# A change to a kernel

A Trainium2 kernel in raw Bass. Each change is traced through the code before it is run; then its result is given, and at the end why.

## The inputs

From the reference program:

~~~python
kernel_name = 'mk_gnn_preln_d4_gnn_r32_7e4ca6'
~~~

The reference program's inputs, by name, type and shape:

~~~text
x: float32 [3125, 256]
src: int32 [53125]
dst: int32 [53125]
edge_type_8: int32 [53125]
edge_weight: float32 [53125]
L0_gnn_w_self: float32 [256, 256]
L0_gnn_w_neigh: float32 [256, 256]
L1_gnn_W1: float32 [256, 128]
L1_gnn_b1: float32 [128]
L1_gnn_W2: float32 [128, 256]
L1_gnn_b2: float32 [256]
L2_gnn_W: float32 [256, 256]
L2_gnn_b: float32 [256]
L3_gnn_W0: float32 [8, 256, 256]
L3_gnn_b0: float32 [256]
L3_gnn_W1: float32 [8, 256, 256]
L3_gnn_b1: float32 [256]
~~~

## The kernel

This version passes the check below. Parts that the changes do not touch are left out, as marked.

~~~python
from contextlib import ExitStack
import numpy as np
import concourse.bass as bass
from concourse import mybir
F32 = mybir.dt.float32
BF16 = mybir.dt.bfloat16
I32 = mybir.dt.int32
U32 = mybir.dt.uint32
ALU = mybir.AluOpType
ACT = mybir.ActivationFunctionType
AXX = mybir.AxisListType.X
P = 128
# ... lines 13 to 25 left out
def build_gnn(nc, x, src, dst, edge_type, edge_weight, w_self, w_neigh, gcn_w1, gcn_b1, gcn_w2,
              gcn_b2, hop_w, hop_b, rel_w0, rel_b0, rel_w1, rel_b1, out):
    N, D = x.shape
    E = src.shape[0]
# ... lines 30 to 34 left out
    CHUNKS = -(-E // P)
    QUAD = 4
    QUADS = CHUNKS // QUAD
    VISITS = QUADS + TILES - 1
    KB = D // P
    BUCKETS = TILES + 1
    QP, QB = 104, 4
    F = QB * P
# ... lines 43 to 45 left out
    BLOCKS = CHUNKS // STAGE
    ROUNDS = CHUNKS // GRING
    BOUNDS = P - 1
    TSHIFT = 7
    assert QP * QB == CHUNKS and CHUNKS % GRING == 0 and GRING == 2 * STAGE
    assert D == 256 and HID == P and E < CHUNKS * P and 1 << TSHIFT == P
    LOADED = [(lo, min(lo + 8, TILES - 1)) for lo in range(0, TILES - 1, 8)] + [(TILES - 1, TILES)]
    NORMED = LOADED[:-2] + [(LOADED[-2][0], TILES)]
    TAIL = E - (CHUNKS - 1) * P
    BCK = TILES + 1
    SLOTS = P * TILES * BCK
    HALF = 13
    PARTS = ((0, HALF), (HALF, TILES))
    HALVES = 2 * TILES
    RECS = 3
    BANKS = 3
    GROUPS = [[list(range(a, min(a + 2, hi))) for a in range(lo, hi, 2)] for lo, hi in PARTS]
    PER_TILE = sum(len(g) for g in GROUPS)
    def groups_until(h):
        return (h // 2) * PER_TILE + (h % 2) * len(GROUPS[0])
    def evicted_by(at):
        return at % 2, at // 2 + 1
    DENSE = ["gcn1", "gcn2", "hop1", "hop2"]
    WIDTH = {"gcn1": HID, "gcn2": HID, "hop1": D, "hop2": D, "rel1": D, "rel2": D}
    BEFORE = {"gcn1": "sage", "gcn2": "gcn1", "hop1": "gcn2", "hop2": "hop1"}
    RELS = ["rel1", "rel2"]
    with ExitStack() as ctx:
        def sb(name, shape, dt=F32):
            return ctx.enter_context(nc.sbuf_tensor(name, shape, dt))
        def psum(name, shape):
            return ctx.enter_context(nc.psum_tensor(name, shape, F32))
        def sem(name):
            return ctx.enter_context(nc.semaphore(name))
        def dram(name, shape):
# ... lines 80 to 86 stand in the diff
        h_sb = sb("h_sb", [P, TILES, D + 1])
        t_sb = sb("t_sb", [P, TILES * D])
        gathered = sb("gathered", [P, GRING * D])
        stream = sb("stream", [P, 2, TILES * P])
# ... lines 91 to 96 stand in the diff
        pos_u = sb("pos_u", [P, CHUNKS], U32)
        idx_rel = sb("idx_rel", [P, CHUNKS], U32)
        stage_idx = sb("stage_idx", [P, STAGE], U32)
        stage_rec = sb("stage_rec", [P, STAGE * 4])
        tails = sb("tails", [P, QB, TILES])
        bounds = sb("bounds", [P, TILES + 1], I32)
        degc = sb("degc", [P, TILES])
        dinv = sb("dinv", [P, TILES, 2])
        hdinv = sb("hdinv", [P, TILES])
        ident = sb("ident", [P, P])
        lower = sb("lower", [P, P])
        ones = sb("ones", [P, P])
        eps = sb("eps", [P, 1])
        wself_t = sb("wself_t", [P, KB, D])
        wneigh_t = sb("wneigh_t", [P, KB, D])
        hopw_t = sb("hopw_t", [P, KB, D])
        w1_sb = sb("w1_sb", [P, KB, HID])
        w2_sb = sb("w2_sb", [P, D])
        relw = sb("relw", [P, KB, REL, D])
        y_sb = sb("y_sb", [P, REL, D])
        b1_sb = sb("b1_sb", [P, HID])
        b2_sb = sb("b2_sb", [P, D])
        hopb_sb = sb("hopb_sb", [P, D])
        relb_sb = sb("relb_sb", [P, 2, D])
        post = sb("post", [P, D + 4])
        turned = sb("turned", [P, 2 * KB, P])
        normed = sb("normed", [P, 2, D])
        normed_t = sb("normed_t", [P, KB, P])
        small = sb("small", [P, 2, 24])
        bnst = sb("bnst", [P, 6])
# ... lines 127 to 130 left out
        drops = sb("drops", [P, 8])
        flag = sb("flag", [P, 1], I32)
# ... lines 133 to 138 left out
        place = gathered[0:QP, 9 * F:10 * F]
        stays = gathered[0:QP, 10 * F:11 * F]
        rank, carried, beyond, over = (gathered[0:QP, 11 * F + k * P:11 * F + (k + 1) * P] for k in range(4))
        spill, limit = (gathered[0:QP, 12 * F + k * P:12 * F + (k + 1) * P] for k in range(2))
        drop = gathered[0:QP, 13 * F:14 * F]
# ... lines 144 to 152 left out
        empty = relw_flat[:, 0:TILES * BCK * 4]
# ... lines 154 to 169 left out
        tile_f, mask, pos = (scratch(CHUNKS) for _ in range(3))
        tile_i = scratch(CHUNKS).bitcast(I32)
        sort_pos = scratch(CHUNKS).bitcast(U32)
        scans = scratch(2 * (256 + CHUNKS))
        scan = [scans[:, k * (256 + CHUNKS):(k + 1) * (256 + CHUNKS)] for k in range(2)]
        tot, base, totals = (scratch(32)[:, 0:BUCKETS] for _ in range(3))
        ends = [scratch(32 + BUCKETS) for _ in range(2)]
        agg = [psum("agg0", [P, 512]), psum("agg1", [P, 512])]
# ... lines 178 to 193 left out
        s_const = sem("constants_made")
        s_prep = sem("prep_dve_steps")
# ... lines 196 to 206 left out
        s_place = sem("places_ready")
        s_place_t = sem("places_turned")
        s_pos = sem("positions_ready")
        s_prefill = sem("buckets_emptied")
# ... lines 211 to 227 left out
        s_drops = sem("drops_counted")
        s_dropmm = sem("drops_summed")
        s_flag = sem("flag_ready")
# ... lines 231 to 269 left out
        S = {}
# ... lines 271 to 303 left out
        def sums(n, t):
            at = 0 if n in ("sage", "sage2") else TILES * (DENSE.index(n) + 1)
            return agg[(at + t) % 2]
# ... lines 307 to 352 left out
            group(lo, 0, first=True)
            with eng.If(lo + 1 < hi):
                with eng.Fori(lo + 1, hi, 2) as q:
                    group(q, 1)
                    group(q + 1, 0)
            with eng.If(((hi + lo) & 1) > 0):
                group(hi, 1)
        def relation_rows(n, t):
            last = TILES - (4 if n == "hop2" else 2)
            if isinstance(t, int) and t >= last:
                rows = gathered[:, (t - last) * REL * D:(t - last + 1) * REL * D]
                return rows.rearrange("p (r d) -> p r d", d=D), False
            return y_sb, True
        def irregular(eng):
            return eng.value_load(flag[0:1, 0:1], min_val=0, max_val=CHUNKS * P)
        def dense(of, t, part):
            lo, hi = PARTS[part]
            return of[t * P:(t + 1) * P, lo * P:hi * P]
        def half(t, part):
            lo, hi = PARTS[part]
            return stream[:, t % 2, lo * P:hi * P]
        @block.sync
        def _(sp):
            def load_x(done):
                for k, (lo, hi) in enumerate(LOADED[:-1]):
                    sp.dma_start(x_sb[:, lo * D:hi * D].rearrange("p (t d) -> p t d", d=D),
                                 x[lo * P:hi * P].rearrange("(t p) d -> p t d", p=P)).then_inc(done, 16)
            def load_last(done):
                sp.dma_start(x_sb[0:LAST, (TILES - 1) * D:TILES * D], x[(TILES - 1) * P:N]).then_inc(done, 16)
            load_x(s_x)
# ... lines 383 to 389 stand in the diff
                             w.rearrange("(m p) i -> p m i", p=P)).then_inc(s_w, 16)
            sp.dma_start(w1_sb[:], gcn_w1.rearrange("(k p) o -> p k o", p=P)).then_inc(s_w, 16)
            sp.dma_start(w2_sb[:], gcn_w2).then_inc(s_w, 16)
# ... lines 393 to 399 stand in the diff
                    last = sp.value_load(bounds[BOUNDS:P, i + 1:i + 2], min_val=0, max_val=QUADS - 1)
                    sp.wait_ge(scat_landed, last + 1)
                    sp.sem_inc(s_passed, 1)
                    if i >= RECS:
                        sp.wait_ge(dw_ready, 2 * (i - RECS) + 2)
                    sp.dma_start(recs[:, i % RECS, :, :], bucketed[:, i * BCK:(i + 1) * BCK, :]
                                 ).then_inc(s_rec[i % RECS], 16)
                if i >= 1:
                    t = i - 1
                    for part in range(2):
                        for at in range(groups_until(2 * t + part + 1))[-2:]:
                            who, done = evicted_by(at)
                            sp.wait_ge(evicted[who], done)
                        sp.dma_start(dense(w_dram, t, part), half(t, part)).then_inc(w_stored[t % 2][part], 16)
                        lo, hi = PARTS[part]
                        sp.dma_start(dense(c_dram, t, part), c_block[:, lo * P:hi * P]).then_inc(c_stored[part], 16)
            def load_relations(w, b, s):
                for j in range(2):
                    sp.dma_start(relb_sb[:, j, :], b.partition_broadcast(P)).then_inc(s, 16)
                for k in range(KB):
                    sp.dma_start(relw[:, k, :, :], w[:, k * P:(k + 1) * P, :].rearrange("r p o -> p r o")
                                 ).then_inc(s, 16)
            sp.wait_ge(s_flag, 1)
            with sp.If(irregular(sp) > 0):
                for part in range(2):
                    sp.wait_ge(c_stored[part], 16 * TILES)
                    for k in range(2):
                        sp.wait_ge(w_stored[k][part], 16 * ((TILES + 1 - k) // 2))
                sp.wait_ge(g_clear, 1)
                load_x(g_x)
                load_last(g_x)
                sp.wait_ge(s_sorted, 16 * CHUNKS)
# ... lines 432 to 445 left out
                    at = TILES * (k + 1) + t
                    for part in range(2):
                        if n == "gcn1":
                            sp.wait_ge(c_stored[part], 16 * (t + 1))
                        if at - 2 < TILES:
                            sp.wait_ge(w_stored[at % 2][part], 16 * ((at - 2) // 2 + 1))
                        sp.wait_ge((half_free, sum_ready)[part], at - 1)
                        sp.dma_start(half(at, part), dense(of, t, part)).then_inc(s_stream[at % 2][part], 16)
                if n == "gcn1":
                    load_relations(rel_w0, rel_b0, s_wrel[0])
            for pi, n in enumerate(RELS):
                if n == "rel1":
                    for g in range(REL // 2):
                        sp.wait_ge(pair_stored[g], 16 * TILES + 1)
                    load_relations(rel_w1, rel_b1, s_wrel[1])
                for q in range(QUADS):
                    sp.wait_ge(s_scat[q % GQ], (q // GQ + (pi + 1) * ROUNDS + 1) * (16 * QUAD))
                    sp.sem_inc(quad_landed, 1)
            sp.wait_ge(s_out, 16 * TILES)
        @block.gpsimd
        def _(pool):
            nc.gpsimd.memset(flat_i[:, 0:QB * P], 0).then_inc(s_fill, 1)
            nc.gpsimd.memset(flat_i[:, QB * P:2 * QB * P], int(PAD_DST)).then_inc(s_fill, 1)
            nc.gpsimd.memset(flat_i[:, 2 * QB * P:3 * QB * P], 0).then_inc(s_fill, 1)
            nc.gpsimd.memset(flat_w, 0.0).then_inc(s_fill, 1)
            nc.gpsimd.memset(flat_next, int(PAD_DST)).then_inc(s_fill, 1)
            nc.gpsimd.memset(x_sb[:, (TILES - 1) * D:TILES * D], 0.0).then_inc(s_fill, 1)
            pool.wait_ge(s_fill, 6)
            pool.sem_inc(s_pad, 1)
            nc.gpsimd.iota(iota[:], pattern=[[1, P]], base=0, channel_multiplier=0,
# ... lines 476 to 481 stand in the diff
            nc.gpsimd.affine_select(out=ident[:], in_=ident[:], compare_op=ALU.not_equal, fill=1.0,
                                    base=0, pattern=[[-1, P]], channel_multiplier=1).then_inc(s_const, 1)
            nc.gpsimd.affine_select(out=lower[:], in_=lower[:], compare_op=ALU.is_ge, fill=1.0,
                                    base=0, pattern=[[-1, P]], channel_multiplier=1).then_inc(s_const, 1)
            nc.gpsimd.memset(ones[:], 1.0).then_inc(s_const, 1)
            nc.gpsimd.memset(eps[:], LN_EPS).then_inc(s_const, 1)
            nc.gpsimd.memset(empty, -1.0).then_inc(s_empty, 1)
            nc.gpsimd.memset(h_sb[:, :, D:D + 1], 1.0).then_inc(s_const, 1)
            pool.wait_ge(s_prefill, 16)
            for q in range(QUADS):
                for k in range(QUAD):
                    c = q * QUAD + k
                    if c % QP == 0:
                        pool.wait_ge(s_edgef, c // QP + 1)
                        pool.wait_ge(s_pos, c // QP + 1)
                    if k == 0 and q >= GQ:
                        pool.wait_ge(s_scat[q % GQ], (q // GQ) * 16 * QUAD)
                    rows = P if c < CHUNKS - 1 else TAIL
                    pool.indirect_dma_start(
                        recs_dram, bass.IndirectOffsetOnAxis(ap=pos_u[0:rows, c:c + 1], axis=0),
                        edges[0:rows, c, :], None).then_inc(s_scat[q % GQ], 16)
                if q >= 2:
                    pool.wait_ge(s_scat[(q - 2) % GQ], ((q - 2) // GQ + 1) * 16 * QUAD)
                    pool.sem_inc(scat_landed, 1)
            for q in range(QUADS - 2, QUADS):
                pool.wait_ge(s_scat[q % GQ], (q // GQ + 1) * 16 * QUAD)
                pool.sem_inc(scat_landed, 1)
            pool.wait_ge(s_flag, 1)
            with pool.If(irregular(pool) > 0):
                pool.wait_ge(s_sort_pos, 1)
                with pool.Fori(0, BLOCKS) as r:
                    nc.gpsimd.tensor_copy(stage_idx[:], sort_pos[:, bass.ds(r * STAGE, STAGE)]
                                          ).then_inc(s_scat_stage, 1)
                    nc.gpsimd.tensor_copy(stage_rec[:].rearrange("p (c f) -> p c f", f=4),
                                          edges[:, bass.ds(r * STAGE, STAGE), :]).then_inc(s_scat_stage, 1)
                    pool.wait_ge(s_scat_stage, r * 2 + 2)
                    pool.sem_inc(s_passed, 1)
                    for k in range(STAGE):
                        pool.indirect_dma_start(
                            sorted_dram, bass.IndirectOffsetOnAxis(ap=stage_idx[:, k:k + 1], axis=0),
                            stage_rec[:, k * 4:(k + 1) * 4], None).then_inc(s_sorted, 16)
                    pool.wait_ge(s_sorted, r * (16 * STAGE) + 16 * STAGE)
                    pool.sem_inc(s_passed, 1)
                pool.wait_ge(s_idx, 2)
                pool.sem_inc(s_passed, 1)
            pool.wait_ge(s_idx, 1)
            for pi, n in enumerate(RELS):
                for g in range(REL // 2):
                    pool.wait_ge(pair_stored[g], 16 * TILES * (pi + 1) + 1)
                for c in range(CHUNKS):
                    slot = c % GRING
                    if c % QUAD == 0:
                        pool.wait_ge(quad_free, pi * (QUADS - 1) + c // QUAD + 1)
                    pool.indirect_dma_start(
                        gathered[:, slot * D:(slot + 1) * D], None, tables[n],
                        bass.IndirectOffsetOnAxis(ap=idx_rel[:, c:c + 1], axis=0)
                    ).then_inc(s_scat[slot // QUAD], 16)
        @block.tensor
# ... lines 540 to 546 stand in the diff
                        pe.wait_ge(s_edgef, first + b - 1)
                    for f in range(4):
                        mm = pe.transpose(y_ps[b % 2][0:P, f // 2, (f % 2) * P:(f % 2) * P + QP],
                                          rows(b, f), ident[0:QP, 0:QP])
                    mm.then_inc(s_flat_t, 1)
            pe.wait_ge(s_flat, 1)
            turn_edges(lambda b, f: flat_f[:, (f * QB + b) * P:(f * QB + b + 1) * P], 0)
            pe.wait_ge(s_diag, QB)
# ... lines 555 to 560 stand in the diff
                for a in range(b + 1):
                    mm = pe.matmul(carry_ps[:, b * TILES:(b + 1) * TILES],
                                   goes_on[a][:, (b - a) * QP:(b - a + 1) * QP], tails[0:QP, a, :],
                                   start=a == 0, stop=a == b)
                mm.then_inc(s_carry, 1)
                pe.wait_ge(s_place, b + 1)
                pe.transpose(pos_ps[:, b * QP:(b + 1) * QP], place[:, b * P:(b + 1) * P], ident[0:QP, 0:QP]
                             ).then_inc(s_place_t, 1)
            pe.wait_ge(s_w, 16 * 8)
            for k in range(3):
                if k >= 1:
                    pe.wait_ge(s_wtc, k)
                for m in range(KB):
                    for j in range(KB):
                        mm = pe.transpose(turn_ps[:, j * KB + m, :],
# ... lines 576 to 583 stand in the diff
                for k, r in enumerate(rows):
                    mm = pe.transpose(turn_ps[:, k, :], r, ident[:])
                mm.then_inc(S[n, "rows_turned"], 1)
            def turn_normed(n, t, b):
                pe.wait_ge(S[n, "normed_ready"], count(n, t) + 1)
                if n == "hop2":
                    pe.wait_ge(S[n, "turned_copied"], min(t + 2, TILES))
                else:
                    pe.wait_ge(S[n, "product2_free"], count(n, t) + 1)
                for k in range(KB):
                    mm = pe.transpose(normed_ps[n][:, k, :], normed[:, b, k * P:(k + 1) * P], ident[:])
                mm.then_inc(S[n, "normed_turned"], 1)
            def product(to, rows_t, blocks, done):
                for k, w in enumerate(blocks):
                    mm = pe.matmul(to, rows_t[:, k, :], w, start=(k == 0), stop=(k == len(blocks) - 1))
                mm.then_inc(done, 1)
            def relations(n, rows_t, t):
                for g in range(REL // 2):
                    pe.wait_ge(S[n, "y_added"], t * (REL // 2) + (g + 1))
                    for k in range(KB):
                        mm = pe.matmul(y_ps[g][:], rows_t[:, k, :], relw[:, k, 2 * g:2 * g + 2, :],
                                       start=(k == 0), stop=(k == KB - 1))
                    mm.then_inc(S[n, "y_ready"], 1)
            halves = [post[:, k * P:(k + 1) * P] for k in range(KB)]
            def columns(*weights):
                return [w[:, k, :] for w in weights for k in range(KB)]
            def sage_turn(n, t):
                turn(n, halves + [h_sb[:, t, k * P:(k + 1) * P] for k in range(KB)], t)
            def sage_table(n, t):
                pe.wait_ge(S[n, "normed_copied"], count(n, t) + 1)
# ... lines 614 to 640 left out
            def degrees(t):
                pe.wait_ge(sum_made, 2 * t + 2)
                for k in range(2):
                    pe.matmul(sums("sage", t)[:, D + 1:D + 2], hot_sum[:, (2 * t + k) % 4, :], ones[:, 0:1],
# ... lines 645 to 682 left out
            with pe.If(irregular(pe) > 0):
# ... lines 684 to 687 left out
                pe.matmul(prod[:, 0:BUCKETS], ones[:], tot, start=True, stop=True)
# ... lines 689 to 693 left out
                def general_group(q, half_, first=False):
                    for k in range(QUAD):
                        pe.wait_ge(g_ready, 1)
                        pe.sem_clear(g_ready)
                        pe.matmul(agg[0][:, 0:2 * P], src_hot[:, 0, 0, :],
                                  pair_hot[:, 0, 0, :, :].rearrange("p k d -> p (k d)"),
                                  start=first and k == 0, stop=True, skip_group_check=True)
                        pe.matmul(agg[1][:, 0:1], pair_hot[:, 0, 0, 1, :], ones[:, 0:1], start=first and k == 0,
# ... lines 702 to 766 left out
            def visits_of(n):
# ... lines 768 to 770 left out
                def group(q, t, b, half_, first=False):
                    u = q + t
                    pe.wait_ge(quad_landed, q + (quads0 + 1))
                    for k in range(QUAD):
                        if k % 2 == 0:
                            pe.wait_ge(onehot_ready, u * 2 + (made0 + k // 2 + 1))
                        mm = pe.matmul(agg[b][:, 0:width], onehot[:, half_ * QUAD + k, :],
                                       gathered[:, bass.ds((q & (GQ - 1)) * (QUAD * D) + k * D, width)],
                                       start=first and k == 0, stop=True, skip_group_check=True)
                        if k % 2 == 1:
                            mm.then_inc(pair_free, 1)
                        elif k == 0 and not first:
                            mm.then_inc(quad_free, 1)
                def visits(t, b, limits):
                    lo, hi = limits
                    pe.wait_ge(agg_free, t + (tiles0 + 1))
                    over_groups(pe, lo, hi, lambda q, half_, first=False: group(q, t, b, half_, first))
                    pe.drain().then_inc(agg_ready, 1)
                return visits
            pe.wait_ge(sum_free, TILES * (len(DENSE) + 1) + 2)
            pe.sem_inc(agg_free, 2)
            pe.sem_inc(quad_free, GQ)
            for n in RELS:
                if n == "rel1":
                    pe.sem_inc(S[n, "y_added"], REL // 2)
                    pe.wait_ge(s_wrel[1], 16 * (KB + 2))
                    pe.sem_inc(S[n, "rows_turned"], 1)
                over_tiles(pe, visits_of(n), parts[n])
        @block.scalar
        def _(act):
            act.wait_ge(s_pad, 1)
            full = (CHUNKS - QP) * P
            for a, to, off in ((dst, flat_i[:, F:2 * F], 0), (dst, flat_next, 1), (src, flat_i[:, 0:F], 0),
                               (edge_type, flat_i[:, 2 * F:3 * F], 0), (edge_weight, flat_w, 0)):
                act.dma_start(to[:, 0:F - P].rearrange("q (b e) -> q b e", e=P),
                              a[off:off + full].rearrange("(b q e) -> q b e", q=QP, e=P)).then_inc(s_edge, 16)
                act.dma_start(to[0:QP - 1, F - P:F],
                              a[off + full:off + full + (QP - 1) * P].rearrange("(q e) -> q e", e=P)
# ... lines 809 to 815 stand in the diff
                if b:
                    act.wait_ge(s_reset_free, b)
                nc.scalar.copy(reset.rearrange("q (s e) -> q s e", e=P),
                               stays[:, b * P:(b + 1) * P].unsqueeze(1).broadcast_to([QP, TILES, P])
                               ).then_inc(s_reset, 1)
            for b in range(QB):
                spread(b)
            for k, w in enumerate((wself_t, wneigh_t, hopw_t)):
                act.wait_ge(s_wt, k + 1)
                nc.scalar.copy(w[:].rearrange("p k o -> p (k o)"),
                               turn_ps[:].rearrange("p k o -> p (k o)")).then_inc(s_wtc, 1)
            for k, (lo, hi) in enumerate(NORMED):
                act.wait_ge(s_mv, hi)
                nc.scalar.activation(rstd_all[:, lo:hi], mv_all[:, lo:hi, 1], ACT.Sqrt, bias=eps[:]).then_inc(s_std, 1)
                act.wait_ge(s_rstd, 2 * (k + 1))
                for t in range(lo, hi):
                    nc.scalar.activation(ht(t), xt(t), ACT.Relu, scale=rstd_all[:, t:t + 1],
                                         bias=shift_all[:, t:t + 1]).then_inc(s_scaled, 1)
            for g in range(REL // 2):
                act.sem_inc(pair_stored[g], 1)
            def copy_turned(n, blocks, t):
                act.wait_ge(S[n, "rows_turned"], count(n, t) + 2)
                nc.scalar.copy(turned[:, 0:blocks, :].rearrange("p k o -> p (k o)"),
                               turn_ps[:, 0:blocks, :].rearrange("p k o -> p (k o)")
                               ).then_inc(S[n, "turned_copied"], 1)
            def copy_normed(n, t):
                act.wait_ge(S[n, "normed_turned"], count(n, t) + 3)
                nc.scalar.copy(normed_t[:], normed_ps[n][:, 0:KB, :]).then_inc(S[n, "normed_copied"], 1)
            def root(n, t):
                act.wait_ge(S[n, "var_ready"], count(n, t) + 1)
                nc.scalar.activation(small[:, 0, 2:3], small[:, 0, 1:2], ACT.Sqrt, bias=eps[:]
# ... lines 847 to 931 left out
            act.wait_ge(s_flag, 1)
            with act.If(irregular(act) > 0):
                staged = stream[:, 0, 0:2 * P]
                with act.Fori(0, TILES) as t:
                    with act.Fori(0, TILES) as s:
                        act.wait_ge(g_done, t * TILES + s + 1)
                        act.sem_inc(s_passed, 1)
                        nc.scalar.copy(staged, agg[0][:, 0:2 * P]).then_inc(g_staged, 1)
                        nc.scalar.copy(degc[:, bass.ds(t, 1)], agg[1][:, 0:1]).then_inc(g_staged, 1)
# ... lines 941 to 964 left out
            }
            static_tiles(None, parts["gcn2"])
            static_tiles(None, parts["hop2"],
                         ordered(parts["hop2"], ("copy_turned", "root", "finish", "copy_normed"),
                                 ((1, "copy_turned"), (2, "root"), (4, "finish"), (2, "copy_normed"), (3, "finish"),
                                  (1, "root"), (1, "copy_normed"), (2, "finish"), (1, "finish"))))
            over_tiles(act, None, parts["rel1"])
            with act.Fori(0, TILES - 1) as t:
                act.wait_ge(S["rel2", "table_ready"], t + 1)
                act.dma_start(out[bass.ds(t * P, P), :], xt(t)).then_inc(s_out, 16)
            act.wait_ge(S["rel2", "table_ready"], TILES)
            act.dma_start(out[(TILES - 1) * P:N, :], x_sb[0:LAST, (TILES - 1) * D:TILES * D]).then_inc(s_out, 16)
        @block.vector
        def _(dve):
            prep = Steps(dve, s_prep, 0, 0)
            def stats(k):
                lo, hi = NORMED[k]
                for t in range(lo, hi):
                    nc.vector.bn_stats(bn_all[:, t, :], xt(t)).then_inc(s_bn, 1)
                dve.wait_ge(s_bn, hi)
                for t in range(lo, hi):
                    nc.vector.bn_aggr(mv_all[:, t, :], bn_all[:, t, :]).then_inc(s_mv, 1)
            def scales(k):
                lo, hi = NORMED[k]
                dve.wait_ge(s_std, k + 1)
                nc.vector.reciprocal(rstd_all[:, lo:hi], rstd_all[:, lo:hi]).then_inc(s_rstd, 1)
                dve.wait_ge(s_rstd, 2 * k + 1)
                nc.vector.scalar_tensor_tensor(shift_all[:, lo:hi], mv_all[:, lo:hi, 0], -1.0, rstd_all[:, lo:hi],
                                               ALU.mult, ALU.mult).then_inc(s_rstd, 1)
            dve.wait_ge(s_edge, 16 * 15)
# ... lines 995 to 1001 stand in the diff
                    nc.vector.tensor_copy(
                        edges[:, b * QP:(b + 1) * QP, :],
                        y_ps[b % 2][:].rearrange("p a (g e) -> p e (a g)", g=2)[:, 0:QP, :]
# ... lines 1005 to 1011 stand in the diff
            by_chunk = dst_tile.rearrange("q (b e) -> q b e", e=P)
            stays_b = stays.rearrange("q (b e) -> q b e", e=P)
            prep(nc.vector.memset(stays_b[:, :, 0:1], 0.0))
            prep(nc.vector.tensor_tensor(stays_b[:, :, 1:P], by_chunk[:, :, 1:P], by_chunk[:, :, 0:P - 1], ALU.is_equal))
            dve.sem_inc(s_stays, 1)
            for b in range(QB):
                nc.vector.tensor_scalar(first_diag[b], ident[0:QP, 0:QP], dst_tile[:, b * P:b * P + 1], None, ALU.mult
                                        ).then_inc(s_diag, 1)
            copy_edges(0)
            dve.wait_ge(s_rows, 1)
            for b in range(QB):
                prep(nc.vector.tensor_scalar(goes_on[b], row_ps[:, b * QP:QB * QP],
                                             dst_tile[:, b * P + P - 1:b * P + P], None, ALU.is_equal))
                nc.vector.tensor_tensor(goes_on[b][:, 0:QP], goes_on[b][:, 0:QP], lower[0:QP, 0:QP], ALU.mult
                                        ).then_inc(s_goes, 1)
            def bounds_and_indices():
                nc.vector.scalar_tensor_tensor(idx_rel[:], edges[:, :, 3], float(NPAD), edges[:, :, 0],
                                               ALU.mult, ALU.add).then_inc(s_idx, 1)
                near = slice(BOUNDS - 31, P)
                group_ends = edges[:].rearrange("p (q k) f -> p q k f", k=QUAD)[near, :, QUAD - 1, 1]
                prep(nc.vector.scalar_tensor_tensor(near_within[near],
                                                    tilebase[near, 0:TILES].unsqueeze(2).broadcast_to([32, TILES, QUADS]),
                                                    float(P - 1),
                                                    group_ends.unsqueeze(1).broadcast_to([32, TILES, QUADS]),
                                                    ALU.add, ALU.is_ge))
                prep(nc.vector.tensor_reduce(groups[near], near_within[near], AXX, ALU.add))
                prep(nc.vector.memset(bounds[near], 0))
# ... lines 1039 to 1044 stand in the diff
            for b in range(QB):
                st, dt = src_tile[:, b * P:(b + 1) * P], dst_tile[:, b * P:(b + 1) * P]
                prep(nc.vector.tensor_tensor(hits3, st.unsqueeze(1).broadcast_to([QP, TILES, P]),
                                             iota[0:QP, 0:TILES].unsqueeze(2).broadcast_to([QP, TILES, P]), ALU.is_equal))
                dve.wait_ge(s_reset, b + 1)
                prep(nc.vector.tensor_tensor_scan(runs, reset, hits, 0.0, ALU.mult, ALU.add))
                dve.sem_inc(s_reset_free, 1)
                nc.vector.tensor_copy(tails[0:QP, b, :], runs3[:, :, P - 1]).then_inc(s_tails, 1)
                prep(nc.vector.tensor_tensor(picked, hits, runs, ALU.mult))
                prep(nc.vector.tensor_reduce(rank, picked3.rearrange("q s e -> q e s"), AXX, ALU.add))
                dve.wait_ge(s_carry, b + 1)
                prep(nc.vector.tensor_tensor(picked3, hits3,
                                             carry_ps[:, b * TILES:(b + 1) * TILES].unsqueeze(2).broadcast_to([QP, TILES, P]),
                                             ALU.mult))
                prep(nc.vector.tensor_reduce(carried, picked3.rearrange("q s e -> q e s"), AXX, ALU.add))
                prep(nc.vector.scalar_tensor_tensor(carried, dt, dt[:, 0:1], carried, ALU.is_equal, ALU.mult))
                prep(nc.vector.scalar_tensor_tensor(rank, rank, -1.0, carried, ALU.add, ALU.add))
                prep(nc.vector.tensor_tensor(limit, st, dt, ALU.is_equal))
                prep(nc.vector.tensor_scalar(limit, limit, float(P), float(P), ALU.mult, ALU.add))
                prep(nc.vector.tensor_tensor(over, rank, limit, ALU.is_ge))
                prep(nc.vector.tensor_reduce(drops[0:QP, b + 1:b + 2], over, AXX, ALU.add))
                prep(nc.vector.tensor_scalar(beyond, rank, float(P), None, ALU.is_ge))
                prep(nc.vector.tensor_scalar(spill, st, -1.0, float(TILES), ALU.mult, ALU.add))
                prep(nc.vector.tensor_tensor(spill, spill, beyond, ALU.mult))
                prep(nc.vector.tensor_tensor(spill, spill, st, ALU.add))
# ... lines 1070 to 1082 stand in the diff
                scales(k)
            dve.wait_ge(s_wtc, 3)
            def norm_stats(n, step, rows):
                step(nc.vector.bn_stats(bnst[:], rows))
                nc.vector.bn_aggr(small[:, 0, 0:2], bnst[:]).then_inc(S[n, "var_ready"], 1)
            def norm_rows(n, step, t, rows, to):
                dve.wait_ge(S[n, "std_ready"], count(n, t) + 1)
                step(nc.vector.reciprocal(small[:, 0, 3:4], small[:, 0, 2:3]))
                step(nc.vector.tensor_scalar(post2n[:], rows, small[:, 0, 0:1], 0.0, ALU.subtract, ALU.max))
                step(nc.vector.tensor_scalar(to, post2n[:], small[:, 0, 3:4], None, ALU.mult))
            def d(t, k):
                return dinv[:, t, k:k + 1]
            def half_d(t):
                return hdinv[:, t:t + 1]
            def rows_free(n, t):
                dve.wait_ge(S[n, "rows_turned"], count(n, t) + 1)
            def normed_free(n, t):
                dve.wait_ge(S[n, "normed_turned"], count(n, t) + 1)
            def relations(n, t):
                rows, shared = relation_rows(n, t)
                for g in range(REL // 2):
                    if shared:
                        dve.wait_ge(pair_stored[g], t * 16 + (16 * TILES * (n == "rel1") + 1))
                    dve.wait_ge(S[n, "y_ready"], t * (REL // 2) + (g + 1))
                    nc.vector.tensor_tensor(rows[:, 2 * g:2 * g + 2, :], y_ps[g][:], relb_sb[:], ALU.add
                                            ).then_inc(S[n, "y_added"], 1)
            def sage_degrees(n, t):
                b = t % 2
                dve.wait_ge(S[n, "rows_ready"], count(n, t) + 1)
                counted = post[:, D + 1:D + 2] if n == "sage" else degc[:, t:t + 1]
# ... lines 1113 to 1116 left out
            def sage_update(n, t):
# ... lines 1118 to 1120 left out
                prep(nc.vector.scalar_tensor_tensor(dinv[:, t, :], small[:, b, 6:8], 0.0, small[:, b, 12:14],
                                                    ALU.is_gt, ALU.mult))
                prep(nc.vector.tensor_scalar(half_d(t), d(t, 1), 0.5, None, ALU.mult))
# ... lines 1124 to 1126 left out
                prep(nc.vector.scalar_tensor_tensor(xt(t), prod[:, 0:D], small[:, b, 15:16], xt(t), ALU.mult, ALU.add))
# ... lines 1128 to 1133 left out
            def localize(t):
                rec, to = recs[:, t % RECS, :, :], local[:, t % 2, :, :]
                dve.wait_ge(s_rec[t % RECS], 16 * (t // RECS + 1))
                prep(nc.vector.tensor_tensor(to[:, 0, 0:TILES], rec[:, 0:TILES, 0], tilebase[:, 0:TILES], ALU.subtract))
                prep(nc.vector.tensor_scalar(to[:, 0, TILES:BCK], rec[:, TILES:BCK, 0], -float(P * t), None, ALU.add))
                prep(nc.vector.tensor_scalar(to[:, 1, :], rec[:, :, 1], -float(P * t), None, ALU.add))
            def onehots(h, what):
# ... lines 1141 to 1143 left out
                def equal(to, field, columns):
                    width = columns.stop - columns.start
                    return nc.vector.tensor_tensor(
                        to, iota[:].unsqueeze(1).broadcast_to([P, width, P]),
# ... lines 1148 to 1161 left out
                if what == "sum":
                    dve.wait_ge(cnt_ready, h + 1)
                    nc.vector.tensor_reduce(hot_sum[:, h % 4, :],
                                            pair_hot[:, h % 2, 0:count + own, 1, :].rearrange("p b d -> p d b"),
                                            AXX, ALU.add).then_inc(sum_made, 1)
# ... lines 1167 to 1201 left out
            def bucket_totals():
# ... lines 1203 to 1205 left out
                prep(nc.vector.tensor_scalar(tile_f, tile_f, float(TILES), None, ALU.min))
                with dve.Fori(0, BUCKETS) as t:
                    step = Steps(dve, s_total_steps, 2, t)
                    step(nc.vector.tensor_scalar(mask, tile_f, iota[:, bass.ds(t, 1)], None, ALU.is_equal))
                    step(nc.vector.tensor_reduce(tot[:, bass.ds(t, 1)], mask, AXX, ALU.add))
# ... lines 1211 to 1219 left out
            with dve.If(irregular(dve) > 0):
# ... lines 1221 to 1227 left out
                prep(nc.vector.tensor_tensor(base, end, totals, ALU.subtract))
                prep(nc.vector.scalar_tensor_tensor(base, base, -1.0, prod[:, 64:64 + BUCKETS], ALU.add, ALU.add))
# ... lines 1230 to 1232 left out
                with dve.Fori(0, BUCKETS) as t:
                    step = Steps(dve, s_rank, 13, t)
                    step(nc.vector.tensor_scalar(scan[0][:, 256:], tile_f, iota[:, bass.ds(t, 1)], None, ALU.is_equal))
# ... lines 1236 to 1239 left out
                    step(nc.vector.scalar_tensor_tensor(mask, scan[1][:, 256:], base[:, bass.ds(t, 1)], mask,
                                                        ALU.add, ALU.mult))
# ... lines 1242 to 1247 left out
                def general_onehots(t, s):
                    def group(q, half_, first=False):
                        for k in range(QUAD):
# ... lines 1251 to 1253 left out
                            nc.vector.tensor_scalar(src_hot[:, 0, 0, :], iota[:], tilebase[:, bass.ds(s, 1)],
                                                    edge[:, 0:1], ALU.add, ALU.is_equal)
                            nc.vector.tensor_scalar(pair_hot[:, 0, 0, 1, :], iota[:], tilebase[:, bass.ds(t, 1)],
# ... lines 1257 to 1259 left out
                            nc.vector.tensor_scalar(pair_hot[:, 0, 0, 0, :], pair_hot[:, 0, 0, 1, :], edge[:, 2:3],
                                                    None, ALU.mult).then_inc(g_ready, 1)
# ... lines 1262 to 1278 left out
            def gcn1_rows(t, b):
# ... lines 1280 to 1288 left out
                step(nc.vector.tensor_scalar(post[:, 0:HID], post[:, 0:HID], d(t, 0), None, ALU.mult))
                step(nc.vector.tensor_tensor(post[:, 0:HID], post[:, 0:HID], b1_sb[:], ALU.add))
                step(nc.vector.tensor_scalar(table("gcn2", t), post[:, 0:HID], 0.0, d(t, 0), ALU.max, ALU.mult))
                dve.sem_inc(S[n, "table_ready"], 1)
            def gcn2_rows(t, b):
# ... lines 1294 to 1299 left out
                step(nc.vector.tensor_scalar(post[:, 0:HID], post[:, 0:HID], d(t, 0), None, ALU.mult))
                dve.sem_inc(S[n, "rows_ready"], 1)
            def gcn2_product(t, b):
# ... lines 1303 to 1309 left out
                step(nc.vector.tensor_scalar(table("hop1", t), ht(t), d(t, 1), None, ALU.mult))
                dve.sem_inc(S[n, "table_ready"], 1)
            def hop(n, t):
# ... lines 1313 to 1318 left out
                if n == "hop1":
                    step(nc.vector.tensor_scalar(ht(t), ht(t), 0.5, None, ALU.mult))
                step(nc.vector.scalar_tensor_tensor(post[:, 0:D], post[:, 0:D], half_d(t), ht(t), ALU.mult, ALU.add))
            def hop1_rows(t, b):
                hop("hop1", t)
                step(nc.vector.tensor_scalar(table("hop2", t), post[:, 0:D], d(t, 1), None, ALU.mult))
# ... lines 1325 to 1340 left out
            def rel1_rows(t, b):
# ... lines 1342 to 1345 left out
                step(nc.vector.tensor_copy(post[:, 0:D], agg[b][:, 0:D]))
# ... lines 1347 to 1349 left out
            def rel2_rows(t, b):
# ... lines 1351 to 1353 left out
                step(nc.vector.tensor_tensor(xt(t), agg[b][:, 0:D], xt(t), ALU.add))
# ... lines 1355 to 1357 left out
            def visits_of(n):
                free0 = RELS.index(n) * 2 * VISITS
                def group(q, t, half_, first=False):
                    u = q + t
                    for k in range(0, QUAD, 2):
# ... lines 1363 to 1365 left out
                        nc.vector.scalar_tensor_tensor(onehot[:, at:at + 2, :],
                                                       iota[:].unsqueeze(1).broadcast_to([P, 2, P]),
# ... lines 1368 to 1403 left out
~~~

## The check

Each version is built for the chip and then run in the instruction-level simulator with its race detector on. The run must end, and the outputs must be finite and agree with the reference within bounds. A version can fail by a data race, a semaphore race, a deadlock, NaN or inf, wrong values, a read of memory that it has not written, or a refusal by the build. The simulator fills memory that was never written with NaN and refuses most reads of bytes that still belong to an earlier tile. The race detector takes semaphore waits and drains, with what follows from them, as order. Queue order serves between TensorE's matmuls and transposes, except in the row-tile case below; on another engine it does not order a compute instruction's write after an earlier compute instruction's read, whatever the distance. It also counts as data races, when nothing orders them, two engines on one PSUM bank and 32-partition quadrant, reads included; two matmuls from different row tiles of one tiling mode into one bank and quadrant; and two Pool instructions in which different Q7 cores both read or both write the same 16 partitions, the cores being counted from each operand's start partition. A wait on an engine's compute instruction covers its earlier compute instructions. Most reads of SBUF or PSUM bytes last written under another tensor's name are refused, padding included.

## Change 1, to the kernel above

~~~diff
--- before.py
+++ after.py
@@ -80,7 +80,7 @@
             return nc.dram_tensor(name, shape, F32).ap()
         tables = {n: dram(f"table_{n}", (REL * NPAD, D)) for n in RELS}
         sorted_dram = dram("edges_sorted", (CHUNKS * P, 4))
-        recs_dram = dram("edges_bucketed", (SLOTS, 4))
+        recs_dram = dram("edges_bucketed", (SLOTS + CHUNKS * P, 4))
         w_dram = dram("weights_dense", (NPAD, NPAD))
         c_dram = dram("counts_dense", (NPAD, NPAD))
         x_sb = sb("x_sb", [P, TILES * D])
@@ -91,6 +91,7 @@
         onehot = sb("onehot", [P, 2 * QUAD, P])
         iota = sb("iota", [P, P])
         tilebase = sb("tilebase", [P, BUCKETS])
+        aside = sb("aside", [P, 1])
         edges = sb("edges", [P, CHUNKS, 4])
         recs = sb("recs", [P, RECS, BCK, 4])
         local = sb("local", [P, 2, 2, BCK])
@@ -383,7 +384,7 @@
             sp.wait_ge(s_pad, 1)
             load_last(s_x)
             sp.wait_ge(s_empty, 1)
-            sp.dma_start(recs_dram.rearrange("(p c) f -> p (c f)", p=P), empty).then_inc(s_prefill, 16)
+            sp.dma_start(recs_dram[0:SLOTS].rearrange("(p c) f -> p (c f)", p=P), empty).then_inc(s_prefill, 16)
             sp.wait_ge(s_edge, 16 * 15)
             for k, w in enumerate((w_self, w_neigh, hop_w)):
                 sp.dma_start(wraw[:, k * KB * D:(k + 1) * KB * D].rearrange("p (m i) -> p m i", m=KB),
@@ -393,7 +394,7 @@
             sp.dma_start(b1_sb[:], gcn_b1.partition_broadcast(P)).then_inc(s_w, 16)
             sp.dma_start(b2_sb[:], gcn_b2.partition_broadcast(P)).then_inc(s_w, 16)
             sp.dma_start(hopb_sb[:], hop_b.partition_broadcast(P)).then_inc(s_w, 16)
-            bucketed = recs_dram.rearrange("(p c) f -> p c f", p=P)
+            bucketed = recs_dram[0:SLOTS].rearrange("(p c) f -> p c f", p=P)
             sp.wait_ge(s_bounds, 1)
             for i in range(TILES + 1):
                 if i < TILES:
@@ -476,6 +477,8 @@
                            allow_small_or_imprecise_dtypes=True).then_inc(s_const, 1)
             nc.gpsimd.iota(tilebase[:], pattern=[[P, BUCKETS]], base=0, channel_multiplier=0,
                            allow_small_or_imprecise_dtypes=True).then_inc(s_const, 1)
+            nc.gpsimd.iota(aside[:], pattern=[[1, 1]], base=SLOTS, channel_multiplier=P,
+                           allow_small_or_imprecise_dtypes=True).then_inc(s_const, 1)
             nc.gpsimd.memset(ident[:], 0.0).then_inc(s_fill, 1)
             nc.gpsimd.memset(lower[:], 0.0).then_inc(s_fill, 1)
             pool.wait_ge(s_fill, 8)
@@ -540,7 +543,7 @@
         def _(pe):
             pe.sem_inc(pair_free, 4)
             pe.sem_inc(sum_free, 2)
-            pe.wait_ge(s_const, 7)
+            pe.wait_ge(s_const, 8)
             def turn_edges(rows, first):
                 for b in range(QB):
                     if first + b >= 2:
@@ -555,6 +558,8 @@
             for b in range(QB):
                 mm = pe.matmul(row_ps[:, b * QP:(b + 1) * QP], ones[0:QP, 0:QP], first_diag[b], start=True, stop=True)
             mm.then_inc(s_rows, 1)
+            pe.wait_ge(s_drops, 1)
+            pe.matmul(agg[0][:, 0:1], ones[0:QP, :], drops[0:QP, 0:1], start=True, stop=True).then_inc(s_dropmm, 1)
             for b in range(QB):
                 pe.wait_ge(s_goes, QB)
                 pe.wait_ge(s_tails, b + 1)
@@ -576,8 +581,8 @@
                                           wraw[:, (k * KB + m) * D + j * P:(k * KB + m) * D + (j + 1) * P], ident[:])
                 mm.then_inc(s_wt, 1)
             pe.wait_ge(s_wtc, 3)
-            pe.wait_ge(s_drops, 1)
-            pe.matmul(agg[0][:, 0:1], ones[0:QP, :], drops[0:QP, 7:8], start=True, stop=True).then_inc(s_dropmm, 1)
+            pe.wait_ge(s_drops, 2)
+            pe.matmul(agg[1][:, 0:1], ones[0:QP, :], drops[0:QP, 7:8], start=True, stop=True).then_inc(s_dropmm, 1)
             pe.wait_ge(s_flag, 1)
             def turn(n, rows, t):
                 pe.wait_ge(S[n, "rows_ready"], count(n, t) + 1)
@@ -809,7 +814,7 @@
                               ).then_inc(s_edge, 16)
                 act.dma_start(to[QP - 1:QP, F - P:F - P + TAIL - off],
                               a[off + full + (QP - 1) * P:E].rearrange("(q e) -> q e", q=1)).then_inc(s_edge, 16)
-            act.wait_ge(s_const, 7)
+            act.wait_ge(s_const, 8)
             nc.scalar.activation(small[:, 0, 20:21], eps[:], ACT.Sqrt).then_inc(s_warm, 1)
             def spread(b):
                 act.wait_ge(s_stays, 1)
@@ -995,7 +1000,7 @@
             for f, k in ((0, 0), (1, 1), (3, 2)):
                 prep(nc.vector.tensor_copy(flat_f[:, f * F:(f + 1) * F], flat_i[:, k * F:(k + 1) * F]))
             nc.vector.tensor_copy(flat_f[:, 2 * F:3 * F], flat_w).then_inc(s_flat, 1)
-            dve.wait_ge(s_const, 7)
+            dve.wait_ge(s_const, 8)
             def copy_edges(first):
                 for b in range(QB):
                     dve.wait_ge(s_flat_t, first + b + 1)
@@ -1005,7 +1010,8 @@
                     ).then_inc(s_edgef, 1)
                 dve.wait_ge(s_edgef, first + QB)
             prep(nc.vector.tensor_tensor(drop, flat_i[:, F:2 * F], flat_next, ALU.is_gt))
-            prep(nc.vector.tensor_reduce(drops[0:QP, 0:1], drop, AXX, ALU.add))
+            nc.vector.tensor_reduce(drops[0:QP, 0:1], drop, AXX, ALU.add).then_inc(s_drops, 1)
+            dve.wait_ge(s_drops, 1)
             for to, k in ((dst_tile, 1), (src_tile, 0)):
                 prep(nc.vector.tensor_scalar(tile_of, flat_i[:, k * F:(k + 1) * F], TSHIFT, None, ALU.logical_shift_right))
                 prep(nc.vector.tensor_copy(to, tile_of))
@@ -1039,6 +1045,8 @@
                 prep(nc.vector.tensor_copy(bounds[near, 1:], groups[near]))
                 dve.sem_inc(s_bounds, 1)
             bounds_and_indices()
+            dve.wait_ge(s_dropmm, 1)
+            prep(nc.vector.tensor_copy(drops[:, 6:7], agg[0][:, 0:1]))
             hits3 = hits.rearrange("q (s e) -> q s e", e=P)
             runs3 = runs.rearrange("q (s e) -> q s e", e=P)
             picked3 = picked.rearrange("q (s e) -> q s e", e=P)
@@ -1070,13 +1078,16 @@
                 prep(nc.vector.scalar_tensor_tensor(spill, dt, float(BCK), spill, ALU.mult, ALU.add))
                 prep(nc.vector.scalar_tensor_tensor(rank, beyond, -float(P), rank, ALU.mult, ALU.add))
                 prep(nc.vector.scalar_tensor_tensor(spill, rank, float(TILES * BCK), spill, ALU.mult, ALU.add))
-                nc.vector.tensor_scalar(place[:, b * P:(b + 1) * P], spill, float(SLOTS - 1), None, ALU.min
-                                        ).then_inc(s_place, 1)
+                prep(nc.vector.tensor_scalar(over, over, drops[0:QP, 6:7], 1.0, ALU.max, ALU.min))
+                prep(nc.vector.tensor_scalar(limit, iota[0:QP, :], aside[0:QP, :], float(b * QP * P), ALU.add, ALU.add))
+                prep(nc.vector.tensor_tensor(limit, limit, spill, ALU.subtract))
+                prep(nc.vector.tensor_tensor(limit, limit, over, ALU.mult))
+                nc.vector.tensor_tensor(place[:, b * P:(b + 1) * P], limit, spill, ALU.add).then_inc(s_place, 1)
                 dve.wait_ge(s_place_t, b + 1)
                 nc.vector.tensor_copy(pos_u[:, b * QP:(b + 1) * QP], pos_ps[:, b * QP:(b + 1) * QP]).then_inc(s_pos, 1)
             nc.vector.tensor_reduce(drops[0:QP, 7:8], drops[0:QP, 0:QB + 1], AXX, ALU.add).then_inc(s_drops, 1)
-            dve.wait_ge(s_dropmm, 1)
-            nc.vector.tensor_copy(flag[:], agg[0][:, 0:1]).then_inc(s_flag, 1)
+            dve.wait_ge(s_dropmm, 2)
+            nc.vector.tensor_copy(flag[:], agg[1][:, 0:1]).then_inc(s_flag, 1)
             dve.wait_ge(s_x, 16 * len(LOADED))
             for k in range(len(NORMED)):
                 stats(k)
~~~

### Trace

1. The diff, hunk by hunk.
- `recs_dram` grows from SLOTS to SLOTS + CHUNKS*P rows of 4.
- New SBUF tensor `aside`, [P, 1] fp32.
- The prefill DMA and `bucketed` are cut to `recs_dram[0:SLOTS]`.
- Pool gets a new iota into `aside` that increments `s_const`.
- The waits on `s_const` in PE, ACT and DVE go from 7 to 8.
- PE gets an early matmul into `agg[0][:, 0:1]` behind `s_drops` 1, which increments `s_dropmm`.
- The late drop matmul moves to `agg[1]` behind `s_drops` 2.
- DVE: the first `drops` reduce increments `s_drops` instead of going through `prep`, and a wait follows.
- DVE: `agg[0]` is copied into `drops[:, 6:7]` after `s_dropmm` 1.
- DVE: the clamp to SLOTS-1 is replaced by five operations on `over`, `limit`, `spill` and `place`.
- DVE: the flag is read from `agg[1]` after `s_dropmm` 2.

2. The count on `s_const`. Pool increments it for `iota`, `tilebase`, `aside`, `ident`, `lower`, `ones`, `eps` and the ones column of `h_sb`. That is 8, and it was 7 without `aside`. The three printed waits all say 8, so no waiter passes early or sticks.

3. `aside` itself. The iota has pattern `[[1, 1]]`, base SLOTS and multiplier P, giving SLOTS + 128p in SBUF on all 128 partitions from partition 0. It is a legal Pool output. PARTS runs from 0 through 13 to TILES, so a TILES near 26 puts SLOTS near 90,000 and the last reserved row near 143,000, far under 2^24. DVE reads `aside[0:QP, :]` only after its `s_const` 8 wait, so the bytes are written and ordered under their own name. The SBUF growth is one padded column, so no space sum is needed.

4. Does `s_drops` become ambiguous? Its only incrementer is DVE. The first increment comes from `nc.vector.tensor_reduce(drops[0:QP, 0:1], ...)`, and the second from the reduce into `drops[0:QP, 7:8]`. PE waits for 1, then for 2. DVE cannot issue the second before it has passed `dve.wait_ge(s_dropmm, 1)`, which needs PE past its first wait. Values 1 and 2 therefore each have one meaning. `s_dropmm` has only PE increments, the second behind `s_drops` 2. That closes the semaphore question.

5. Can the new handshake lock? DVE makes `s_drops` 1 before `dst_tile`, `s_diag` and `copy_edges(0)`. PE passes the edge transposes and `s_diag`, issues the row sums with `s_rows`, finds `s_drops` at 1, and issues the matmul. DVE meanwhile takes `s_rows`, makes `s_goes`, does the bounds, and waits for `s_dropmm` 1. PE needs nothing from beyond that wait to reach the matmul. PE then blocks on `s_tails` 1, which DVE produces after the wait. No cycle forms.

6. The early matmul's operands. `ones[0:QP, :]` is [104, 128] and `drops[0:QP, 0:1]` is [104, 1], with the output [128, 1] in one bank. Both inputs are written: `ones` by Pool behind `s_const`, `drops` column 0 behind `s_drops`. With `start=True` the output overwrites. By the Trainium skill's PSUM page, a starting matmul clears the bits of the whole bank in the quadrants written, which hurts only another open accumulation group there. The row matmuls are already closed by `stop=True`, and the carry groups begin later.

7. Does `agg[0]` share a bank with `row_ps`, `carry_ps` or `pos_ps`? DVE reads `row_ps` between `s_rows` and `s_goes` while PE may run the early matmul, so sharing would be a bank conflict. The declarations of these three are left out. `agg0` is its own [P, 512] tensor, a full bank. No printed line makes it the home of `row_ps`. This stays a residual risk, not a finding.

8. The DVE read of `agg[0][:, 0:1]` waits on `s_dropmm` 1, carried by the matmul. The next printed write of `agg[0]` follows `pe.wait_ge(s_flag, 1)`, which DVE raises after all four b trips. The copy goes through `prep`, so it is complete by then. For `agg[1]`, the flag copy waits for `s_dropmm` 2 and `s_flag` gates PE in the same way. Ordered.

9. Column 6 of `drops`. The copy writes 128 partitions, and the reads take `drops[0:QP, 6:7]`. The trip reduces write columns 1 to 4 and the final reduce reads columns 0 to 4, so column 6 does not pollute the flag.

10. The new arithmetic, regular input. Column 6 is 0. `over` is rank ≥ limit, 0 for all edges. Then max(over, 0) and min with 1 give 0, `limit` becomes 0, and `place` equals `spill`. After the subtraction of P for `beyond`, rank is 0 to 127, so the largest place is 127*TILES*BCK + (TILES-1)*BCK + TILES = SLOTS-1. The lost clamp could matter at most to padding, whose destination tile may pass TILES. Padding lies in the tail of chunk 415, and the scatter there uses `rows = TAIL`, so those positions are not used.

11. With over = 1: b = 0, q = 0, e = 0 gives SLOTS; b = 3, q = 103, e = 127 gives SLOTS + 312*128 + 103*128 + 127 = SLOTS + 53247, the last row of the enlarged tensor. Could subtract-then-add round? For unsorted edges with a rank in the tens of thousands, `spill` could pass 2^24 and the sum could be off by a few. Those rows are not read, and the irregular branch rebuilds from `edges`. The effect could be a duplicate aside slot on such an input.

12. Hazards within a trip. `over` is changed after the `prep` reduce that reads it; `limit` is rewritten after `over` was made through `prep`. The last operation carries `s_place`. Before the next trip rewrites `limit` or `spill`, DVE waits for `s_place_t`, and PE reached that only through `s_place`. Both of the last operation's inputs are therefore free. `place` slices are disjoint per b. The scalar operands are one fp32 pointer and one immediate, legal on DVE.

13. The removed `prep` on the first reduce is replaced by `dve.wait_ge(s_drops, 1)`, so `drop` is free before later reuse.

14. DRAM. The prefill fills 0:SLOTS and `bucketed` reads 0:SLOTS, the same view as before. The aside rows are written at most and never read.

15. Weighed: nothing certain fails. The riskiest new access is the early PE write of `agg[0][:, 0:1]` beside the DVE reads of prep PSUM; `dve.wait_ge(s_dropmm, 1)` closes its own read, and only an unseen alias could break it. The forecast is a pass.

Verdict before the run: it passes the check (chance of passing: 80 in 100).

### Result

The version passed the check.

## Why change 1 passed

A near version failed with a data race:

~~~text
RaceCondition: Single-core race (core 0)
WRITE(gathered) without proper synchronization with prior op READ(gathered) which is DVE instruction #6, but this WRITE is only synchronized with DVE instructions through #5.
Prior Instruction I-18717 : DVE TensorReduce wait:S[prep_dve_steps]>=4 out=[dt.float32@drops_set:[[8, 104], [1, 1]]] in=[dt.float32@gathered_set+6656:[[8192, 104], [1, 512]]] op=AluOpType.add axis=AxisListType.X  update:S[drops_counted]++1
[cut]
~~~

From that version to this one:

~~~diff
--- before.py
+++ after.py
@@ -1012,4 +1012,5 @@
             prep(nc.vector.tensor_tensor(drop, flat_i[:, F:2 * F], flat_next, ALU.is_gt))
             nc.vector.tensor_reduce(drops[0:QP, 0:1], drop, AXX, ALU.add).then_inc(s_drops, 1)
+            dve.wait_ge(s_drops, 1)
             for to, k in ((dst_tile, 1), (src_tile, 0)):
                 prep(nc.vector.tensor_scalar(tile_of, flat_i[:, k * F:(k + 1) * F], TSHIFT, None, ALU.logical_shift_right))
~~~

The easiest place to break was the reduce that used to go through `prep`: `nc.vector.tensor_reduce(drops[0:QP, 0:1], drop, AXX, ALU.add).then_inc(s_drops, 1)`. It now increments `s_drops`, so the next `prep` step no longer waits for it. The line `dve.wait_ge(s_drops, 1)` restores that order.

The near version lacks only this line. Its message names the reduce as DVE instruction #6: three `prep` copies, the `flat_w` copy, the `is_gt`, then the reduce. Its own wait, `S[prep_dve_steps]>=4`, matches the three copies and the `is_gt`. The offset 6656 is 13 * 512, which is `drop`.

The message does not print the writer. It is likely the first `logical_shift_right` into `tile_of`, instruction #7. Ordered only through #5, it would overwrite `drop` while #6 may still be reading. Later `prep` steps wait on #7, which covers #6. The definition of `tile_of` is left out, so the overlap is inferred.

The deciding rule is the stated check: on an engine other than TensorE, queue order does not order a compute instruction's write after an earlier compute instruction's read; a wait does. The message confirms it.

On a chip. No chip run of this version is shown, and a pass in the simulator leaves that open.

The trace in hindsight. The forecast was right. Step 13 decided it, naming the removed `prep`, the wait and the reuse of `drop`, though briefly and without the likely writer `tile_of`. 

Recounts that hold: 8 increments of `s_const`, largest regular place SLOTS - 1, last aside row SLOTS + 53247.

Step 15 ranked the early `agg[0]` write as riskiest; the near version failed at step 13's place instead. Step 7 rested on left-out PSUM declarations, and the pass settles that no alias trips the checker there. Step 3's "TILES near 26" is a guess from `HALF`. Step 11's rounding on irregular input is not run as far as the result shows, and stays open.

To carry over. When an instruction on VectorE is taken out of a step-and-wait helper to signal another semaphore, check that a wait that covers it, on the new semaphore or on a later compute instruction, or an explicit drain stands before the next write that may reuse the bytes it reads.
